# A change to a kernel

A Trainium2 kernel in raw Bass. Each change is traced through the code before it is run; then its result is given, and at the end why.

## The inputs

From the reference program:

~~~python
kernel_name = 'mk_xattn_seq_d2_seqx_r4_a4f9e6'
~~~

The reference program's inputs, by name, type and shape:

~~~text
x: float32 [2, 1024, 256]
ctx_1024: float32 [2, 77, 256]
L0_xattn_Wq: float32 [256, 256]
L0_xattn_bq: float32 [256]
L0_xattn_Wk: float32 [256, 256]
L0_xattn_bk: float32 [256]
L0_xattn_Wv: float32 [256, 256]
L0_xattn_bv: float32 [256]
L1_xattn_sa_in_w: float32 [768, 256]
L1_xattn_sa_in_b: float32 [768]
L1_xattn_sa_out_w: float32 [256, 256]
L1_xattn_sa_out_b: float32 [256]
L1_xattn_ln1_g: float32 [256]
L1_xattn_ln1_b: float32 [256]
L1_xattn_cq_w: float32 [256, 256]
L1_xattn_cq_b: float32 [256]
L1_xattn_ck_w: float32 [256, 256]
L1_xattn_ck_b: float32 [256]
L1_xattn_cv_w: float32 [256, 256]
L1_xattn_cv_b: float32 [256]
L1_xattn_co_w: float32 [256, 256]
L1_xattn_co_b: float32 [256]
L1_xattn_ln2_g: float32 [256]
L1_xattn_ln2_b: float32 [256]
L1_xattn_w1: float32 [1024, 256]
L1_xattn_b1: float32 [1024]
L1_xattn_w2: float32 [256, 1024]
L1_xattn_b2: float32 [256]
L1_xattn_ln3_g: float32 [256]
L1_xattn_ln3_b: float32 [256]
~~~

## The kernel

This version passes the check below. Parts that the changes do not touch are left out, as marked.

~~~python
import itertools
import concourse.bass as bass
from concourse import mybir
from contextlib import ExitStack
FP32 = mybir.dt.float32
F32R = mybir.dt.float32r
ALU = mybir.AluOpType
ACT = mybir.ActivationFunctionType
AX = mybir.AxisListType
BATCH, SEQ, DIM = 2, 1024, 256
HEADS = 16
HD = DIM // HEADS
CTX = 77
TOK = BATCH * SEQ
FF = 1024
EPS = 1e-5
SCALE = HD ** -0.5
P = 128
KC = DIM // P
NT = TOK // P
BLK = 512
NB = TOK // BLK
TPB = BLK // P
QUAD = 4
NG = BATCH * HEADS // QUAD
HALVES = SEQ // BLK
NQ = NG * HALVES
PARTS = 2
PAIR = QUAD // 2
CTXP = CTX + 1
HALF = P // 2
BANDS = [(0, 0), (0, 1), (1, 0)]
SROWS = len(BANDS) * HD
MROWS = SROWS + PARTS
SB = 4
SIDES = 2
C_BQ0, C_BK0, C_SAQ, C_SAK, C_CQ, C_CK, C_G1, C_B1, C_G2, C_B2, C_G3, C_B3, C_F1 = range(0, 26, 2)
B_V0, B_VS, B_SO, B_CV, B_CO, B_F2 = range(6)
PER = {"proj_q0": 2, "proj_k0": 2, "proj_kc": 2, "vals_c": 4, "t_ln1": 2, "proj_q1": 2,
       "proj_k1": 2, "vals_s": 4, "t_a1": 2, "out_1": 4, "t_ln2": 2, "proj_q2": 2,
       "t_a2": 2, "out_2": 4, "t_ln3": 2, "up": 8, "down": 4}
def block_of(stage, tb, first=0, count=None):
    return [(stage, tb, i) for i in range(first, first + (count or PER[stage]))]
def chunks(i, *stages, tb):
    return [(stage, tb, i) for stage in stages]
def one_in_two(first, work):
    return {first + 2 * n: [w] for n, w in enumerate(work)}
UNDER_A0 = {
# ... lines 49 to 92 left out
CHORES = ("x1", "stats", "norm", "load", "keys", "stack", "pads", "values")
class Attention:
    def __init__(self, index, key_tiles, keys, lead, rows_ahead, rows_at, buffers, under):
        self.name = f"a{index}"
        self.kt = key_tiles
        self.keys = keys
        self.steps = NQ * key_tiles
        self.last = self.steps + 3
        self.whole = key_tiles > 1
# ... lines 102 to 107 left out
        self.before = [("max", self.name, u) for u in range(lead)]
# ... lines 109 to 111 left out
    def units_of(self, t):
        n = self.units // self.kt
        return range(self.lead + t * n, min(self.lead + (t + 1) * n, NQ * self.units))
    def side(self, t):
        q, kt = divmod(t, self.kt)
        n = self.units // self.kt
        work = [((i + 1) * QUAD // n - 1, ("max", self.name, u)) for i, u in enumerate(self.units_of(t))]
        if kt == self.rows_at and q + self.rows_ahead < NQ:
            work.append((2, ("rows", self.name, q + self.rows_ahead)))
        if t >= 2 and (t - 2) % self.kt == self.kt - 1 and (t - 2) // self.kt < NQ:
            work.append((3, ("out", self.name, (t - 2) // self.kt)))
        more = [w for w in self.under.get(t, []) if w[0] not in CHORES]
        work += [(min(i, QUAD - 1) if len(more) > 1 else 2, w) for i, w in enumerate(more)]
        return sorted(work, key=lambda w: w[0])
    def stacks_at(self, t):
        at = {g: HALVES * self.kt * (g - self.buffers + 1) for g in range(self.buffers, NG)}
        for k in range(NQ // BATCH * self.kt):
            for w in self.products(k):
                for g in range(QUAD + 2 * w[2], QUAD + 2 * w[2] + 2) if w[0][:5] == "proj_" else []:
                    at[g] = max(at[g], k)
        return [g for g, k in at.items() if t == k]
    def products(self, t):
        return [w for w in self.under.get(t, []) if w[0] in PER]
    def chores(self, t):
        return [w for w in self.under.get(t, []) if w[0] in CHORES]
A0 = Attention(0, 1, CTX, lead=6, rows_ahead=2, rows_at=0, buffers=4, under=UNDER_A0)
A1 = Attention(1, SEQ // P, P, lead=22, rows_ahead=1, rows_at=6, buffers=3, under=UNDER_A1)
A2 = Attention(2, 1, CTX, lead=6, rows_ahead=2, rows_at=0, buffers=4, under=UNDER_A2)
A1.t0 = A0.steps
A2.t0 = A0.steps + A1.steps
ATT = {att.name: att for att in (A0, A1, A2)}
AFTER_GROUP = {("a1", 0): (A0, 5), ("a1", 1): (A0, 6), ("a1", 2): (A0, 7), ("a2", "keys"): (A1, 5),
               ("a2", 0): (A1, 5), ("a2", 1): (A1, 6), ("a2", 2): (A1, 6), ("a2", 3): (A1, 7)}
BEFORE_A0 = [("proj_k0", 0), ("proj_q0", 0), ("keys", "a0"), ("proj_q0", 1), ("stack", "a0", 0), ("vals_c", 0),
             ("values", "a0", 0), ("stack", "a0", 1), ("proj_q0", 2), ("stack", "a0", 2), ("proj_q0", 3),
             ("side", A0, 0, len(A0.before)), ("stack", "a0", 3)]
BEFORE_A1 = [("stack", "a1", 0), ("stack", "a1", 1), ("vals_s", 0), ("x1", 2), ("vals_s", 1), ("x1", 3),
             ("stack", "a1", 2), ("norm", 0, 2), ("side", A1, 0, 2), ("t_ln1", 2),
             ("norm", 0, 3), ("side", A1, 2, 4), ("t_ln1", 3)]
SPREAD = [(stage, tb, i, 1) for stage, tb in (("proj_q1", 2), ("proj_k1", 2), ("proj_q1", 3), ("proj_k1", 3))
          for i in range(KC)]
BEFORE_A1 += [w for i, chunk in enumerate(SPREAD) for w in (("side", A1, 2 * i + 4, 2 * i + 6), chunk)]
BEFORE_A1 += [("values", "a1", 0), ("side", A1, 2 * len(SPREAD) + 4, len(A1.before)), ("vals_s", 2), ("vals_s", 3),
              ("proj_kc", 0)]
BEFORE_A2 = []
# ... lines 157 to 159 left out
PLAN = [(BEFORE_A0, A0), (BEFORE_A1, A1), (BEFORE_A2, A2), (AFTER_A2, None)]
def last_half(tb):
    return (tb // HALVES) * (NQ // BATCH) + (QUAD - 1) * HALVES + tb % HALVES
def xattn_kernel(nc, xT_d, x_d, cT_d, ident_d, cols_d, rows_d, wq0, wk0, wv0, sa_w, so_w,
                 cqw, ckw, cvw, cow, w1, w2, out):
    q_parts = nc.dram_tensor("q_parts", [3, PARTS, BATCH * DIM, SEQ], FP32).ap()
    k_parts = nc.dram_tensor("k_parts", [PARTS, BATCH * DIM, SEQ], FP32).ap()
    c_parts = nc.dram_tensor("c_parts", [2, PARTS, DIM, BATCH * CTXP], FP32).ap()
    ctx = ExitStack()
    with ctx:
        def sb(name, shape, dt=FP32):
            return ctx.enter_context(nc.sbuf_tensor(name, shape, dt))
        def sem(name):
            return ctx.enter_context(nc.semaphore(name))
        fm = sb("fm", [P, KC, TOK])
        X = sb("X", [P, NT, DIM])
        A = sb("A", [P, NT, DIM])
        V = sb("V", [P, NG, SEQ // P, QUAD * HD])
        w_1 = V[:, 0:NG // 2].rearrange("p a b c -> p (a b c)").rearrange("p (k f) -> p k f", k=KC)
        w_2 = V[:, NG // 2:NG].rearrange("p a b c -> p (a b c)").rearrange("p (k f) -> p k f", k=FF // P)
        early = sb("early", [P, KC, 10 * DIM])
        w_q0, w_k0, w_v0, w_cq, w_ck, w_cv, w_so = [early[:, :, n * DIM:(n + 1) * DIM] for n in range(7)]
        w_sa = early[:, :, 7 * DIM:10 * DIM]
        w_co = sb("w_co", [P, KC, DIM])
        ctxT = sb("ctxT", [P, KC, BATCH, CTXP])
        Vc = sb("Vc", [P, 2, BATCH, DIM])
        stacks = sb("stacks", [P, A1.buffers, 2, PAIR, SEQ], F32R)
        Kst = [stacks[:, n, 0] for n in range(A1.buffers)]
        Kc = Kst[2].rearrange("p n t -> p (n t)")[:, 0:HEADS // 2 * BATCH * CTXP] \
            .rearrange("p (n t) -> p n t", n=HEADS // 2)
        Qst = [stacks[:, n, 1] for n in range(A1.buffers)]
        QST = {"a0": [Qst[0], Kst[0], Qst[1], Qst[2]], "a1": Qst, "a2": [Qst[2], Qst[0], Kst[0], Qst[1]]}
        Vst = sb("Vst", [P, 2, A1.kt, QUAD, 32])
        prob = sb("prob", [P, 2, QUAD, BLK])
        hid = [prob[:, :, :, :].rearrange("p a h t -> p (a h t)").rearrange("p (f t) -> p f t", f=FF // P),
               early[:, :, :].rearrange("p k n -> p (k n)")[:, 0:FF // P * BLK]
               .rearrange("p (f t) -> p f t", f=FF // P)]
        pvT = sb("pvT", [P, 2, BLK])
        split = sb("split", [P, SB, PARTS, BLK], F32R)
        mrow = sb("mrow", [TPB * PARTS * QUAD, 2, P], F32R)
        nm = sb("nm", [P, 2, 2, TPB, QUAD])
        na = sb("na", [P, 2, QUAD, TPB])
        mp = sb("mp", [P, 2, P], F32R)
        rden = sb("rden", [P, 2, TPB, QUAD])
        spacer = sb("spacer", [P, 16])
        zeros = sb("zeros", [HD, BLK])
        ident = sb("ident", [P, P])
        cols = sb("cols", [P, 32])
        bc = sb("bc", [P, 6, DIM])
        stats = sb("stats", [P, NT, 6])
        mv = sb("mv", [P, NT, 2])
        rstd = sb("rstd", [P, NT])
        nexp = sb("nexp", [P, NT])
        SM = ctx.enter_context(nc.psum_tensor("SM", [P, 4, BLK], FP32))
        ST = ctx.enter_context(nc.psum_tensor("ST", [P, 3, BLK], FP32))
        PV = ctx.enter_context(nc.psum_tensor("PV", [P, BLK], FP32))
        ring = [ST[:, 0, :], ST[:, 1, :], ST[:, 2, :], PV[:, :]]
        def side_bank(att, w):
            k = (PLACE[w] - SIDE_0[att.name]) % SIDES
            return SM[:, k * 2:(k + 1) * 2, :].rearrange("p n c -> p (n c)")
        def values_of(t):
            b, i = divmod(t, SEQ // P)
            return V[:, b * QUAD:(b + 1) * QUAD, i, :]
# ... lines 223 to 232 left out
        pool_step = sem("pool_step")
        pad_ready = sem("pad_ready")
# ... lines 235 to 262 left out
        keys_in = sem("keys_in")
        stack_in = {att.name: [sem(f"{att.name}_stack{n}") for n in range(att.buffers)]
                    for att in (A0, A1, A2)}
        BEFORE = {"a1": "a0", "a2": "a1"}
        LAST_CHUNK = {"a0": "proj_q0", "a1": "proj_k1", "a2": "proj_q2"}
        QP = {"a0": q_parts[0], "a1": q_parts[1], "a2": q_parts[2]}
        KP = {"a0": c_parts[0], "a1": k_parts, "a2": c_parts[1]}
        VC = {"a0": Vc[:, 0], "a2": Vc[:, 1]}
        SPLITS = {
# ... lines 272 to 278 left out
        GAINS = {"t_ln1": (C_G1, C_B1), "t_ln2": (C_G2, C_B2), "t_ln3": (C_G3, C_B3)}
        READER = {"vals_c": v_ready, "vals_s": v_ready, "out_1": x_added[1], "out_2": x_added[2], "down": x_added[3],
                  "up": hid_ready}
        READ, PLACE, CHUNK = {}, {}, {}
        ring_order, counts, SIDE_0, RING_END = [], {}, {}, {}
        def enlist_side(att, w):
            PLACE[w] = counts["side"]
            counts["side"] += 1
            READ[w] = (side_read, counts["side"])
            if w[0] in SPLITS:
                CHUNK[w] = len(CHUNK)
        counts["side"] = 0
        for between, att in PLAN:
# ... lines 292 to 312 left out
        def side_in_bank(w):
            return side_done, PLACE[w] + 1
# ... lines 315 to 329 left out
        def width_of(w):
            return BLK if SPLITS[w[0]][3] == "x" else BATCH * CTXP
        def stored(eng, w):
            for k in range(SB):
                if n := len(range(k, CHUNK[w] + 1, SB)):
                    eng.wait_ge(parts_stored[k], 16 * n)
        block = ctx.enter_context(nc.Block())
        @block.sync
        def _(sp):
            def load(tile, src, done):
                sp.dma_start(tile, src.rearrange("(k p) n -> p k n", p=P)).then_inc(done, 16)
            for b in range(BATCH):
                load(ctxT[:, :, b, 0:CTX], cT_d[:, b * CTX:(b + 1) * CTX], in_k0)
# ... lines 343 to 353 left out
            def late_load(what):
                if what < NB:
                    tokens = slice(what * TPB, (what + 1) * TPB)
                    sp.dma_start(X[:, tokens, :], x_d.rearrange("(t p) d -> p t d", p=P)[:, tokens, :]) \
                      .then_inc(in_x, 16)
                else:
                    tile, src = ((w_sa, sa_w), (w_so, so_w), (w_cq, cqw), (w_co, cow))[what - NB]
                    load(tile[:, :, :], src, in_w)
            def store_parts(w):
                stage, tb, mc = w
                n, width = CHUNK[w], width_of(w)
                if width == BLK:
                    b, c = divmod(tb * BLK, SEQ)
                    dst = SPLITS[stage][4][:, b * DIM + mc * P:b * DIM + (mc + 1) * P, c:c + width]
                else:
                    dst = SPLITS[stage][4][:, mc * P:(mc + 1) * P, :]
                sp.wait_ge(*READ[w])
                sp.dma_start(dst.rearrange("r p t -> p r t"), split[:, n % SB, :, 0:width].bitcast(FP32)) \
                  .then_inc(parts_stored[n % SB], 16)
            def stack(att, g):
                n = g % att.buffers
                if g >= att.buffers:
                    sp.wait_ge(st_done, (att.t0 + (g - att.buffers + 1) * HALVES * att.kt) * QUAD)
                elif (att.name, g) in AFTER_GROUP:
                    old, last = AFTER_GROUP[att.name, g]
                    sp.wait_ge(st_done, (old.t0 + (last + 1) * HALVES * old.kt) * QUAD)
                if g % 2 == 0:
                    stored(sp, (LAST_CHUNK[att.name], 2 * (g // QUAD) + 1, g % QUAD // 2))
                if g == 0:
                    sp.wait_ge(pad_ready, 3 if att is A1 else 1)
                heads = slice(g * QUAD * HD, (g + 1) * QUAD * HD)
                for side in range(2):
                    rows = slice(side * HALF + SROWS, (side + 1) * HALF)
                    sp.dma_start(QST[att.name][n][rows, :, :].bitcast(FP32).rearrange("p n (c t) -> p (n c) t", t=BLK),
                                 zeros[:, :].unsqueeze(1).to_broadcast([HD, PAIR * HALVES, BLK])) \
                      .then_inc(stack_in[att.name][n], 16)
                for band, (kpart, qpart) in enumerate(BANDS):
                    for side in range(2):
                        rows = slice(side * HALF + band * HD, side * HALF + (band + 1) * HD)
                        if att.whole:
                            sp.dma_start(Kst[n][rows, :, :].bitcast(FP32), KP[att.name][kpart, heads, :]
                                         .rearrange("(n s d) t -> s d n t", s=2, d=HD)[side]) \
                              .then_inc(stack_in[att.name][n], 16)
                        sp.dma_start(QST[att.name][n][rows, :, :].bitcast(FP32), QP[att.name][qpart, heads, :]
                                     .rearrange("(n s d) t -> s d n t", s=2, d=HD)[side]) \
                          .then_inc(stack_in[att.name][n], 16)
            def chore(w):
                att = ATT[w[1]] if w[0] in ("keys", "stack") else None
                if w[0] == "keys":
                    if att is A0:
                        stored(sp, ("proj_k0", 0, 1))
                        sp.wait_ge(pad_ready, 1)
                    else:
                        old, last = AFTER_GROUP["a2", "keys"]
                        sp.wait_ge(st_done, (old.t0 + (last + 1) * HALVES * old.kt) * QUAD)
                    for band, (kpart, _qpart) in enumerate(BANDS):
                        for side in range(2):
                            rows = slice(side * HALF + band * HD, side * HALF + (band + 1) * HD)
                            sp.dma_start(Kc[rows, :, :].bitcast(FP32), KP[att.name][kpart]
                                         .rearrange("(n s d) t -> s d n t", s=2, d=HD)[side]) \
                              .then_inc(keys_in, 16)
                elif w[0] == "load":
                    late_load(w[1])
                elif w[0] == "stack":
                    stack(att, w[2])
            def side(w):
                if w[0] == "rows":
                    att, q = ATT[w[1]], w[2]
                    g, j = divmod(q, HALVES)
                    sp.wait_ge(*READ[w])
                    for c in range(QUAD):
                        side, n = divmod(c, PAIR)
                        rows = slice(side * HALF + SROWS, side * HALF + MROWS)
                        sp.dma_start(QST[att.name][g % att.buffers][rows, n, j * BLK:(j + 1) * BLK].bitcast(FP32),
                                     mrow[c * PARTS * TPB:(c + 1) * PARTS * TPB, q % 2, :].bitcast(FP32)) \
                          .then_inc(rows_in[q % 2], 16)
            def between(stages):
                for stage, tb, *more in stages:
                    if stage == "side":
                        for w in tb.before[more[0]:more[1]]:
                            side(w)
                    elif stage in SPLITS:
                        for w in block_of(stage, tb, *more):
                            store_parts(w)
                    elif stage in CHORES:
                        chore((stage, tb, *more))
            def attention(att):
                for t in range(att.last):
                    for _slot, w in att.side(t):
                        side(w)
                    for w in att.products(t):
                        if w[0] in SPLITS:
                            store_parts(w)
                    for w in att.chores(t):
                        chore(w)
                    for g in att.stacks_at(t):
                        stack(att, g)
# ... lines 451 to 453 left out
            attention(A1)
            sp.wait_ge(vst_ready, A1.g0 + NG)
            load(w_1, w1, in_ffn)
            load(w_2, w2, in_ffn)
            between(BEFORE_A2)
            attention(A2)
            for t in range(NT):
                sp.wait_ge(x_added[3], t + 1)
                sp.dma_start(out[t * P:(t + 1) * P, :], X[:, t, :]).then_inc(out_done, 16)
            sp.wait_ge(out_done, 16 * NT)
        @block.tensor
        def _(pe):
            mm = nc.tensor.matmul
            BY_TOKEN = {"vals_s": (w_sa, 2 * DIM), "out_1": (w_so, 0), "out_2": (w_co, 0)}
            def product(w, ps):
                stage, tb, i = w
                if i == 0:
                    pe.wait_ge(*input_of(w))
                if w == ("proj_q1", 0, 0):
                    pe.wait_ge(in_w, 16 * 4)
                if stage in SPLITS:
                    weight, w0, *_r = SPLITS[stage]
                    width = width_of(w)
                    for k in range(KC):
                        src = fm[:, k, tb * BLK:(tb + 1) * BLK] if width == BLK \
                            else ctxT[:, k].rearrange("p b c -> p (b c)")
                        last = mm(ps[:, 0:width], weight[:, k, w0 + i * P:w0 + (i + 1) * P],
                                  src, start=(k == 0), stop=(k == KC - 1))
                elif stage[:2] == "t_":
                    for n in range(TPB):
                        last = nc.tensor.transpose(ps[:, n * P:(n + 1) * P],
                                                   A[:, tb * TPB + n, i * P:(i + 1) * P], ident[:, :])
                elif stage in BY_TOKEN:
                    weight, w0 = BY_TOKEN[stage]
                    t0 = (tb * TPB + i) * P
                    for k in range(KC):
                        last = mm(ps[:, 0:DIM], fm[:, k, t0:t0 + P], weight[:, k, w0:w0 + DIM],
                                  start=(k == 0), stop=(k == KC - 1))
                elif stage == "vals_c":
                    weight, b = (w_v0, w_cv)[i // BATCH], i % BATCH
                    for k in range(KC):
                        last = mm(ps[0:CTX, 0:DIM], ctxT[:, k, b, 0:CTX], weight[:, k, :],
                                  start=(k == 0), stop=(k == KC - 1))
                elif stage == "up":
                    for k in range(KC):
                        last = mm(ps[:, 0:BLK], w_1[:, k, i * P:(i + 1) * P], fm[:, k, tb * BLK:(tb + 1) * BLK],
                                  start=(k == 0), stop=(k == KC - 1))
                else:
                    for f in range(FF // P):
                        last = mm(ps[:, 0:DIM], hid[tb % 2][:, f, i * P:(i + 1) * P], w_2[:, f, :],
                                  start=(f == 0), stop=(f == FF // P - 1))
                return last
            def keys_of(att, g, h, kt):
                n, s = divmod(h, 2)
                rows = slice(s * HALF, (s + 1) * HALF)
                if att.whole:
                    return Kst[g % att.buffers][rows, n, kt * P:(kt + 1) * P]
                b, n0 = g // QUAD, (g % QUAD) * PAIR
                return Kc[rows, n0 + n, b * CTXP:b * CTXP + CTX]
            def side(host, w):
                i, first = PLACE[w], SIDE_0[host.name]
                if i - first >= SIDES:
                    pe.wait_ge(side_read, i - SIDES + 1)
                elif first > 0:
                    pe.wait_ge(side_read, first)
                ps = side_bank(host, w)
                kind = w[0]
                att, which = (ATT[w[1]], w[2]) if kind in ("max", "rows", "out") else (None, None)
                if kind == "max":
                    q, v = divmod(which, att.units)
                    g, j = divmod(q, HALVES)
                    Q = QST[att.name][g % att.buffers]
                    if which == 0 and not att.whole:
                        pe.wait_ge(keys_in, 16 * 2 * len(BANDS) * (1 if att is A0 else 2))
                    if v == 0 and j == 0:
                        pe.wait_ge(stack_in[att.name][g % att.buffers],
                                   16 * 2 * (len(BANDS) * (2 if att.whole else 1) + 1) * (g // att.buffers + 1))
                    if att.whole:
                        tile, n, c = v // 4, v // 2 % 2, v % 2
                        c0 = j * BLK + tile * P
                        for s in range(2):
                            rows = slice(s * HALF, (s + 1) * HALF)
                            last = mm(ps[:, s * BLK:(s + 1) * BLK], Q[rows, n, c0:c0 + P],
                                      Kst[g % att.buffers][rows, n, c * BLK:(c + 1) * BLK], start=True, stop=True)
                    else:
                        b, n0 = g // QUAD, (g % QUAD) * PAIR
                        for tile, n, s in itertools.product(range(2), range(PAIR), range(2)):
                            c0 = j * BLK + (2 * v + tile) * P
                            at = s * BLK + (tile * PAIR + n) * CTXP
                            rows = slice(s * HALF, (s + 1) * HALF)
                            last = mm(ps[:, at:at + CTXP], Q[rows, n, c0:c0 + P],
                                      Kc[rows, n0 + n, b * CTXP:(b + 1) * CTXP], start=True, stop=True)
                elif kind == "rows":
                    if PLACE[w] < A0.lead + 2:
                        pe.wait_ge(in_ident, 16)
                        pe.wait_ge(pad_ready, 2)
                    pe.wait_ge(mp_ready, att.q0 + which + 1)
                    last = nc.tensor.transpose(ps[:, 0:P], mp[:, which % 2, :].bitcast(FP32), ident[:, :])
                elif kind == "out":
                    pe.wait_ge(pv_out, att.q0 + which + 1)
                    for n in range(TPB):
                        last = nc.tensor.transpose(ps[:, n * P:(n + 1) * P],
                                                   pvT[:, which % 2, n * P:(n + 1) * P], ident[:, :])
                else:
                    last = product(w, ps)
                last.then_inc(side_done, 1)
            def between(stages):
                for stage, tb, *more in stages:
                    if stage == "side":
                        for w in tb.before[more[0]:more[1]]:
                            side(tb, w)
                    elif stage in PER:
                        for w in block_of(stage, tb, *more):
                            r = PLACE[w]
                            if r >= len(ring):
                                pe.wait_ge(*READ[ring_order[r - len(ring)]])
                            product(w, ring[r % len(ring)]).then_inc(mm_ready, 1)
            def ring_empty(att):
                for w in ring_order[RING_END[att.name] - len(ring):RING_END[att.name]]:
                    pe.wait_ge(*READ[w])
            def attention(att):
                def scores(t, h):
                    q, kt = divmod(t, att.kt)
                    g, j = divmod(q, HALVES)
                    n = (att.t0 + t) * QUAD + h
                    if kt == 0 and h == 0:
                        pe.wait_ge(rows_in[q % 2], 16 * QUAD * ((att.q0 + q) // 2 + 1))
                    if n >= 3:
                        pe.wait_ge(exp_done, n - 2)
                    rows = slice(h % 2 * HALF, (h % 2 + 1) * HALF)
                    mm(ST[0:att.keys, n % 3, :], keys_of(att, g, h, kt),
                       QST[att.name][g % att.buffers][rows, h // 2, j * BLK:(j + 1) * BLK], start=True, stop=True) \
                        .then_inc(st_done, 1)
                def values(t):
                    q, kt = divmod(t, att.kt)
                    g = q // HALVES
                    if kt == 0:
                        pe.wait_ge(vst_ready, att.g0 + g + 1)
                        if att.q0 + q >= 1:
                            pe.wait_ge(pv_out, att.q0 + q)
                    pe.wait_ge(exp_done, (att.t0 + t + 1) * QUAD)
                    for h in range(QUAD):
                        last = mm(PV[h * 32:(h + 1) * 32, :], Vst[:, g % 2, kt, h, :], prob[:, t % 2, h, :],
                                  start=(kt == 0), stop=(kt == att.kt - 1))
                    last.then_inc(pv_done, 1)
                ring_empty(att)
                pe.wait_ge(pad_ready, 2)
                for t in range(att.last):
                    work = att.side(t)
                    for n in range(PAIR):
                        for h in range(2 * n, 2 * n + 2) if t < att.steps else []:
                            scores(t, h)
                        if n == 1 and 1 <= t <= att.steps:
                            values(t - 1)
                        for slot, w in work:
                            if slot // 2 == n:
                                side(att, w)
            between(BEFORE_A0)
            attention(A0)
            between(BEFORE_A1)
            attention(A1)
            between(BEFORE_A2)
            attention(A2)
            pe.wait_ge(in_ffn, 32)
            between(AFTER_A2)
        @block.scalar
        def _(act):
# ... lines 621 to 624 left out
            def high(w, ps):
                n, width = CHUNK[w], width_of(w)
                c = SPLITS[w[0]][2] + w[2]
                if n >= SB:
                    act.wait_ge(parts_stored[n % SB], 16 * (n // SB))
                act_fn(split[:, n % SB, 0, 0:width], ps[:, 0:width], ACT.Identity, bias=cols[:, c:c + 1]) \
                    .then_inc(high_ready, 1)
            def between(stages):
                for stage, tb, *more in stages:
                    for w in block_of(stage, tb, *more) if stage in PER else []:
                        ps, i = ring[PLACE[w] % len(ring)], w[2]
                        if stage in SPLITS:
                            act.wait_ge(mm_ready, PLACE[w] + 1)
                            high(w, ps)
                        elif stage in ("t_a1", "t_a2"):
                            act.wait_ge(mm_ready, PLACE[w] + 1)
                            act_fn(fm[:, i, tb * BLK:(tb + 1) * BLK], ps, ACT.Copy).then_inc(fm_ready, 1)
                        elif stage in GAINS:
                            gain, bias = GAINS[stage]
                            act.wait_ge(mm_ready, PLACE[w] + 1)
                            act_fn(fm[:, i, tb * BLK:(tb + 1) * BLK], ps, ACT.Identity,
                                   bias=cols[:, bias + i:bias + i + 1],
                                   scale=cols[:, gain + i:gain + i + 1]).then_inc(fm_ready, 1)
                        elif stage == "up":
                            act.wait_ge(mm_ready, PLACE[w] + 1)
                            if i == 0 and tb >= 2:
                                act.wait_ge(mm_ready, PLACE["down", tb - 2, TPB - 1] + 1)
                            act_fn(hid[tb % 2][:, i, :], ps, ACT.Gelu, bias=cols[:, C_F1 + i:C_F1 + i + 1]) \
                                .then_inc(hid_ready, 1)
            def values_out(att, q):
                act.wait_ge(pv_done, att.t0 + (q + 1) * att.kt)
                if q >= 2:
                    act.wait_ge(*side_in_bank(("out", att.name, q - 2)))
                elif att is not A0:
                    act.wait_ge(*side_in_bank(("out", BEFORE[att.name], NQ + q - 2)))
                act_fn(pvT[:, q % 2, :], PV[:, :], ACT.Copy).then_inc(pv_out, 1)
            def attention(att):
                for t in range(att.last):
                    q = t // att.kt - 1 if t % att.kt == 0 and 1 <= t <= att.steps else None
                    if t < att.steps and att.t0 + t >= 2:
                        act.wait_ge(pv_done, att.t0 + t - 1)
                    for pair in range(PAIR):
                        for h in range(2 * pair, 2 * pair + 2) if t < att.steps else []:
                            n = (att.t0 + t) * QUAD + h
                            act.wait_ge(st_done, n + 1)
                            act_fn(prob[0:att.keys, t % 2, h, :], ST[0:att.keys, n % 3, :], ACT.Exp, scale=SCALE) \
                                .then_inc(exp_done, 1)
                        if pair == 1 and q is not None:
                            values_out(att, q)
                        for slot, w in att.side(t):
                            if slot // 2 == pair and w[0] in SPLITS:
                                act.wait_ge(*side_in_bank(w))
                                high(w, side_bank(att, w))
            between(BEFORE_A0)
            act.wait_ge(pad_ready, 2)
            attention(A0)
            between(BEFORE_A1)
            attention(A1)
            between(BEFORE_A2)
            attention(A2)
            between(AFTER_A2)
        @block.vector
        def _(dve):
            vec = nc.vector
            def groups_of(x):
                return x.rearrange("p (g c) -> p g c", g=QUAD)
# ... lines 691 to 717 left out
            def statistics(n, tb):
                for i in range(TPB):
                    t = tb * TPB + i
                    if n == 0:
                        dve.wait_ge(x1_ready, t + 1)
                    else:
                        dve.wait_ge(*READ[f"out_{n}", tb, i])
                    vec.bn_stats(stats[:, t, :], X[:, t, :]).then_inc(stat_ready, 1)
                for t in range(tb * TPB, (tb + 1) * TPB):
                    dve.wait_ge(stat_ready, n * NT + t + 1)
                    vec.bn_aggr(mv[:, t, :], stats[:, t, :]).then_inc(mv_ready, 1)
            def chore(w):
                if w[0] == "x1":
# ... lines 731 to 733 left out
                    for t in range(tb * TPB, (tb + 1) * TPB):
                        vec.tensor_tensor(X[:, t, :], X[:, t, :], A[:, t, :], ALU.add).then_inc(x1_ready, 1)
                    statistics(0, tb)
                elif w[0] == "stats":
                    statistics(w[1], w[2])
                elif w[0] == "norm":
                    n, tb = w[1], w[2]
                    dve.wait_ge(rstd_ready, n * NB + tb + 1)
                    for t in range(tb * TPB, (tb + 1) * TPB):
                        vec.tensor_scalar(A[:, t, :], X[:, t, :], mv[:, t, 0:1], rstd[:, t:t + 1],
                                          ALU.subtract, ALU.mult).then_inc(norm_ready, 1)
            def side(host, w):
                ps = side_bank(host, w)
                kind = w[0]
                att, which = (ATT[w[1]], w[2]) if kind in ("max", "rows", "out") else (None, None)
                if kind == "max":
                    q, v = divmod(which, att.units)
                    if v == 0 and att.q0 + q >= 2:
                        dve.wait_ge(mp_ready, att.q0 + q - 1)
                    dve.wait_ge(*side_in_bank(w))
                    if att.whole:
                        tile, n, c = v // 4, v // 2 % 2, v % 2
                        ins = vec.tensor_reduce(nm[:, q % 2, c, tile, 2 * n:2 * n + 2],
                                                ps.rearrange("p (s k) -> p s k", s=2), AX.X, ALU.max, negate=True)
                    else:
                        ins = vec.tensor_reduce(nm[:, q % 2, 0, 2 * v:2 * v + 2, :]
                                                .rearrange("p i (n s) -> p s (i n)", s=2),
                                                ps.rearrange("p (s k) -> p s k", s=2)[:, :, 0:2 * PAIR * CTXP]
                                                .rearrange("p s (m k) -> p s m k", k=CTXP),
                                                AX.X, ALU.max, negate=True)
                elif kind == "rows":
                    if (att.q0 + which) // 2:
                        dve.wait_ge(rows_in[which % 2], 16 * QUAD * ((att.q0 + which) // 2))
                    dve.wait_ge(*side_in_bank(w))
                    ins = vec.tensor_copy(mrow[:, which % 2, :], ps[0:TPB * PARTS * QUAD, 0:P])
                elif kind == "out":
                    g, j = divmod(which, HALVES)
                    heads = ps[:, 0:BLK].rearrange("p (i h c) -> p i h c", i=TPB, h=QUAD)
                    dve.wait_ge(*side_in_bank(w))
                    vec.reciprocal(rden[:, which % 2], heads[:, :, :, HD:HD + 1].rearrange("p i h c -> p i (h c)")) \
                        .then_inc(rd_done, 1)
                    dve.wait_ge(rd_done, att.q0 + which + 1)
                    b, h0 = g // QUAD, (g % QUAD) * QUAD
                    t0 = b * (SEQ // P) + j * TPB
                    dst = A[:, t0:t0 + TPB, h0 * HD:(h0 + QUAD) * HD].rearrange("p i (h d) -> p i h d", h=QUAD)
                    ins = vec.tensor_tensor(dst, heads[:, :, :, 0:HD],
                                            rden[:, which % 2].unsqueeze(3).to_broadcast([P, TPB, QUAD, HD]),
                                            ALU.mult)
                else:
                    dve.wait_ge(*side_in_bank(w))
                    ins = read_out(w, ps)
                ins.then_inc(side_read, 1)
                if kind == "max" and v == att.units - 1:
                    halves = [nm[:, q % 2, c].rearrange("p i (n s) -> p s n i", s=2) for c in range(2)]
                    dve.wait_ge(*READ[w])
                    by_side = na[:, q % 2].rearrange("p (s n) i -> p s n i", s=2)
                    if att.whole:
                        ins = vec.tensor_tensor(by_side, halves[0], halves[1], ALU.min)
                    else:
                        ins = vec.tensor_copy(by_side, halves[0])
                    ins.then_inc(max_ready, 1)
            def between(stages):
                for stage, tb, *more in stages:
                    if stage == "side":
                        for w in tb.before[more[0]:more[1]]:
                            side(tb, w)
                    elif stage in CHORES:
                        chore((stage, tb, *more))
                    elif stage in SPLITS or stage in READER and stage != "up":
                        for w in block_of(stage, tb, *more):
                            dve.wait_ge(mm_ready, PLACE[w] + 1)
                            read_out(w, ring[PLACE[w] % len(ring)]).then_inc(READ[w][0], 1)
                        if stage in ("out_1", "out_2"):
                            statistics(int(stage[-1]), tb)
            def attention(att):
                for t in range(att.last):
                    for _slot, w in att.side(t):
                        side(att, w)
                    for w in att.chores(t):
                        chore(w)
            dve.wait_ge(in_k0, 16 * 3)
            vec.tensor_copy(ctxT[:, :, :, CTX:CTXP], ctxT[:, :, :, CTX - 1:CTX]).then_inc(ctx_padded, 1)
            dve.wait_ge(in_cols, 16)
            between(BEFORE_A0)
            attention(A0)
            between(BEFORE_A1)
            attention(A1)
            between(BEFORE_A2)
            attention(A2)
            between(AFTER_A2)
        @block.gpsimd
        def _(pool):
            gp = nc.gpsimd
            steps = [0]
            used = [0]
            def step(ins):
                ins.then_inc(pool_step, 1)
                steps[0] += 1
                pool.wait_ge(pool_step, steps[0])
            def space():
                used[0] += 1
                return gp.memset(spacer[:, used[0]:used[0] + 1], 0.0)
            def ones(n):
                for s in range(2):
                    step(gp.memset(Kst[n][s * HALF + 32:(s + 1) * HALF, :, :].bitcast(FP32), 1.0))
                space().then_inc(pad_ready, 1)
            step(gp.memset(zeros[:, :], 0.0))
            ones(2)
            step(gp.memset(Vst[:, :, :, :, :], 0.0))
            step(gp.memset(Vst[:, :, :, :, HD:HD + 1], 1.0))
            step(gp.memset(prob[64:P, :, :, :], 0.0))
            step(gp.memset(mp[:, :, :].bitcast(FP32), 0.0))
            step(gp.memset(nexp[:, :], -0.5))
            ones(1)
            def stationary(att, g):
                if g >= 2:
                    pool.wait_ge(pv_done, att.t0 + (g - 1) * HALVES * att.kt)
                elif att is not A0:
                    old = ATT[BEFORE[att.name]]
                    pool.wait_ge(pv_done, old.t0 + (NG - 1 + g) * HALVES * old.kt)
                    if att is A2:
                        step(space())
                        step(gp.memset(Vst[64:P, g % 2, 0, :, :], 0.0))
                        step(gp.memset(Vst[0:CTX, g % 2, 0, :, HD:HD + 1], 1.0))
                if att is A0 and g == 0:
                    pool.wait_ge(v_ready, PER["vals_c"])
                if att.whole:
                    if g % QUAD == 0:
                        pool.wait_ge(*READ["vals_s", 2 * (g // QUAD) + 1, TPB - 1])
                    gp.tensor_copy(Vst[:, g % 2, :, :, 0:HD], V[:, g].rearrange("p k (h d) -> p k h d", h=QUAD)) \
                        .then_inc(vst_ready, 1)
                else:
                    b, h0 = g // QUAD, (g % QUAD) * QUAD
                    src = VC[att.name][0:CTX, b, h0 * HD:(h0 + QUAD) * HD]
                    gp.tensor_copy(Vst[0:CTX, g % 2, 0, :, 0:HD], src.rearrange("p (h d) -> p h d", h=QUAD)) \
                        .then_inc(vst_ready, 1)
            def pads():
                old, last = AFTER_GROUP["a1", 0]
                pool.wait_ge(st_done, (old.t0 + (last + 1) * HALVES * old.kt) * QUAD)
                step(space())
                ones(0)
            def side(w):
                if w[0] != "max" or w[2] % ATT[w[1]].units != ATT[w[1]].units - 1:
                    return
                q = w[2] // ATT[w[1]].units
                n = ATT[w[1]].q0 + q
                pool.wait_ge(max_ready, n + 1)
                if q >= 2:
                    pool.wait_ge(*side_in_bank(("rows", w[1], q - 2)))
                elif w[1] in BEFORE:
                    pool.wait_ge(*side_in_bank(("rows", BEFORE[w[1]], NQ + q - 2)))
                a, m = na[:, q % 2], mp[:, q % 2, 0:TPB * PARTS * QUAD].rearrange("p (c r i) -> p c r i", c=QUAD, r=PARTS)
                gp.tensor_copy(m[:, :, 0, :], a).then_inc(mp_high, 1)
                pool.wait_ge(mp_high, n + 1)
                gp.tensor_tensor(m[:, :, 1, :], a, m[:, :, 0, :].bitcast(FP32), ALU.subtract).then_inc(mp_ready, 1)
            def rsqrt(n, tb):
                pool.wait_ge(mv_ready, n * NT + (tb + 1) * TPB)
                a = rstd[:, tb * TPB:(tb + 1) * TPB]
                gp.tensor_scalar(a, mv[:, tb * TPB:(tb + 1) * TPB, 1], EPS, None, ALU.add).then_inc(var_ready, 1)
                pool.wait_ge(var_ready, n * NB + tb + 1)
                gp.tensor_tensor(a, a, nexp[:, 0:TPB], ALU.pow).then_inc(rstd_ready, 1)
            def add_bias(n, tb):
                pool.wait_ge(norm_ready, n * NT + (tb + 1) * TPB)
                for t in range(tb * TPB, (tb + 1) * TPB):
                    ins = gp.tensor_tensor(X[:, t, :], X[:, t, :], bc[:, (B_SO, B_CO, B_F2)[n], :], ALU.add)
                ins.then_inc(bias_added, 1)
            def chore(w):
                if w[0] == "pads":
                    pads()
                elif w[0] == "values":
                    stationary(ATT[w[1]], w[2])
                elif w[0] in ("x1", "stats"):
                    rsqrt(0 if w[0] == "x1" else w[1], w[-1])
            def between(stages):
                for stage, tb, *more in stages:
                    if stage == "side":
                        for w in tb.before[more[0]:more[1]]:
                            side(w)
                    elif stage in CHORES:
                        chore((stage, tb, *more))
                        if stage == "norm":
                            add_bias(tb, *more)
                    elif stage in ("out_1", "out_2"):
                        rsqrt(int(stage[-1]), tb)
            def attention(att):
                for t in range(att.last):
                    q, kt = divmod(t, att.kt)
                    if kt == 0 and q % 2 == 0 and q // 2 + 1 < NG:
                        stationary(att, q // 2 + 1)
                    for _slot, w in att.side(t):
                        side(w)
                    for w in att.chores(t):
                        chore(w)
                    for w in att.chores(t - 1):
                        if w[0] == "norm":
                            add_bias(w[1], w[2])
# ... lines 930 to 936 left out
def kernel(**inputs):
# ... lines 938 to 950 left out
    rows = _np.stack([L0["bv"], sa_b[2 * DIM:], L1["sa_out_b"], L1["cv_b"], L1["co_b"], L1["b2"]])
# ... lines 952 to 959 left out
    for name, a in arrays:
        a = _np.ascontiguousarray(a)
        feeds[f"in_{name}"] = a
        args.append(nc.dram_tensor(f"in_{name}", a.shape, _mybir.dt.from_np(a.dtype), kind="ExternalInput").ap())
    args.append(nc.dram_tensor("out_0", (TOK, DIM), _mybir.dt.float32, kind="ExternalOutput").ap())
# ... lines 965 to 968 left out
~~~

## The check

Each version is built for the chip and then run in the instruction-level simulator with its race detector on. The run must end, and the outputs must be finite and agree with the reference within bounds. A version can fail by a data race, a semaphore race, a deadlock, NaN or inf, wrong values, a read of memory that it has not written, or a refusal by the build. The simulator fills memory that was never written with NaN and refuses most reads of bytes that still belong to an earlier tile.

## Change 1, to the kernel above

~~~diff
--- before.py
+++ after.py
@@ -140,7 +140,7 @@
 A1.t0 = A0.steps
 A2.t0 = A0.steps + A1.steps
 ATT = {att.name: att for att in (A0, A1, A2)}
-AFTER_GROUP = {("a1", 0): (A0, 5), ("a1", 1): (A0, 6), ("a1", 2): (A0, 7), ("a2", "keys"): (A1, 5),
+AFTER_GROUP = {("a1", 0): (A0, 5), ("a1", 1): (A0, 6), ("a1", 2): (A0, 7), ("a2", "keys"): (A0, 7),
                ("a2", 0): (A1, 5), ("a2", 1): (A1, 6), ("a2", 2): (A1, 6), ("a2", 3): (A1, 7)}
 BEFORE_A0 = [("proj_k0", 0), ("proj_q0", 0), ("keys", "a0"), ("proj_q0", 1), ("stack", "a0", 0), ("vals_c", 0),
              ("values", "a0", 0), ("stack", "a0", 1), ("proj_q0", 2), ("stack", "a0", 2), ("proj_q0", 3),
@@ -185,8 +185,7 @@
         Vc = sb("Vc", [P, 2, BATCH, DIM])
         stacks = sb("stacks", [P, A1.buffers, 2, PAIR, SEQ], F32R)
         Kst = [stacks[:, n, 0] for n in range(A1.buffers)]
-        Kc = Kst[2].rearrange("p n t -> p (n t)")[:, 0:HEADS // 2 * BATCH * CTXP] \
-            .rearrange("p (n t) -> p n t", n=HEADS // 2)
+        Kc = sb("Kc", [P, BATCH, HEADS // 2, 2, CTXP], F32R)
         Qst = [stacks[:, n, 1] for n in range(A1.buffers)]
         QST = {"a0": [Qst[0], Kst[0], Qst[1], Qst[2]], "a1": Qst, "a2": [Qst[2], Qst[0], Kst[0], Qst[1]]}
         Vst = sb("Vst", [P, 2, A1.kt, QUAD, 32])
@@ -380,7 +379,7 @@
                 if g % 2 == 0:
                     stored(sp, (LAST_CHUNK[att.name], 2 * (g // QUAD) + 1, g % QUAD // 2))
                 if g == 0:
-                    sp.wait_ge(pad_ready, 3 if att is A1 else 1)
+                    sp.wait_ge(pad_ready, 4 if att is A1 else 1)
                 heads = slice(g * QUAD * HD, (g + 1) * QUAD * HD)
                 for side in range(2):
                     rows = slice(side * HALF + SROWS, (side + 1) * HALF)
@@ -409,9 +408,11 @@
                     for band, (kpart, _qpart) in enumerate(BANDS):
                         for side in range(2):
                             rows = slice(side * HALF + band * HD, side * HALF + (band + 1) * HD)
-                            sp.dma_start(Kc[rows, :, :].bitcast(FP32), KP[att.name][kpart]
-                                         .rearrange("(n s d) t -> s d n t", s=2, d=HD)[side]) \
-                              .then_inc(keys_in, 16)
+                            for b in range(BATCH):
+                                sp.dma_start(Kc[rows, b, :, side, :].bitcast(FP32),
+                                             KP[att.name][kpart, :, b * CTXP:(b + 1) * CTXP]
+                                             .rearrange("(n s d) t -> s d n t", s=2, d=HD)[side]) \
+                                  .then_inc(keys_in, 16)
                 elif w[0] == "load":
                     late_load(w[1])
                 elif w[0] == "stack":
@@ -509,7 +510,7 @@
                 if att.whole:
                     return Kst[g % att.buffers][rows, n, kt * P:(kt + 1) * P]
                 b, n0 = g // QUAD, (g % QUAD) * PAIR
-                return Kc[rows, n0 + n, b * CTXP:b * CTXP + CTX]
+                return Kc[:, b, n0 + n, s, 0:CTX]
             def side(host, w):
                 i, first = PLACE[w], SIDE_0[host.name]
                 if i - first >= SIDES:
@@ -524,7 +525,7 @@
                     g, j = divmod(q, HALVES)
                     Q = QST[att.name][g % att.buffers]
                     if which == 0 and not att.whole:
-                        pe.wait_ge(keys_in, 16 * 2 * len(BANDS) * (1 if att is A0 else 2))
+                        pe.wait_ge(keys_in, 16 * 2 * BATCH * len(BANDS) * (1 if att is A0 else 2))
                     if v == 0 and j == 0:
                         pe.wait_ge(stack_in[att.name][g % att.buffers],
                                    16 * 2 * (len(BANDS) * (2 if att.whole else 1) + 1) * (g // att.buffers + 1))
@@ -537,12 +538,11 @@
                                       Kst[g % att.buffers][rows, n, c * BLK:(c + 1) * BLK], start=True, stop=True)
                     else:
                         b, n0 = g // QUAD, (g % QUAD) * PAIR
-                        for tile, n, s in itertools.product(range(2), range(PAIR), range(2)):
+                        for tile, n in itertools.product(range(2), range(PAIR)):
                             c0 = j * BLK + (2 * v + tile) * P
-                            at = s * BLK + (tile * PAIR + n) * CTXP
-                            rows = slice(s * HALF, (s + 1) * HALF)
-                            last = mm(ps[:, at:at + CTXP], Q[rows, n, c0:c0 + P],
-                                      Kc[rows, n0 + n, b * CTXP:(b + 1) * CTXP], start=True, stop=True)
+                            at = tile * BLK + n * 2 * CTXP
+                            last = mm(ps[:, at:at + 2 * CTXP], Q[:, n, c0:c0 + P],
+                                      Kc[:, b, n0 + n].rearrange("p s c -> p (s c)"), start=True, stop=True)
                 elif kind == "rows":
                     if PLACE[w] < A0.lead + 2:
                         pe.wait_ge(in_ident, 16)
@@ -580,7 +580,7 @@
                         pe.wait_ge(rows_in[q % 2], 16 * QUAD * ((att.q0 + q) // 2 + 1))
                     if n >= 3:
                         pe.wait_ge(exp_done, n - 2)
-                    rows = slice(h % 2 * HALF, (h % 2 + 1) * HALF)
+                    rows = slice(h % 2 * HALF, (h % 2 + 1) * HALF) if att.whole else slice(0, P)
                     mm(ST[0:att.keys, n % 3, :], keys_of(att, g, h, kt),
                        QST[att.name][g % att.buffers][rows, h // 2, j * BLK:(j + 1) * BLK], start=True, stop=True) \
                         .then_inc(st_done, 1)
@@ -598,16 +598,27 @@
                     last.then_inc(pv_done, 1)
                 ring_empty(att)
                 pe.wait_ge(pad_ready, 2)
+                def score_units(first, count):
+                    for n in range(first, min(first + count, att.steps * QUAD)):
+                        scores(*divmod(n, QUAD))
+                if att.whole:
+                    score_units(0, 3)
                 for t in range(att.last):
                     work = att.side(t)
+                    if att.whole and 1 <= t <= att.steps:
+                        values(t - 1)
                     for n in range(PAIR):
-                        for h in range(2 * n, 2 * n + 2) if t < att.steps else []:
-                            scores(t, h)
-                        if n == 1 and 1 <= t <= att.steps:
-                            values(t - 1)
+                        if att.whole:
+                            score_units(t * QUAD + 3 + 2 * n, 2 - n)
+                        else:
+                            score_units(t * QUAD + 2 * n, 2)
+                            if n == 1 and 1 <= t <= att.steps:
+                                values(t - 1)
                         for slot, w in work:
                             if slot // 2 == n:
                                 side(att, w)
+                    if att.whole:
+                        score_units(t * QUAD + 6, 1)
             between(BEFORE_A0)
             attention(A0)
             between(BEFORE_A1)
@@ -669,7 +680,9 @@
                             act.wait_ge(st_done, n + 1)
                             act_fn(prob[0:att.keys, t % 2, h, :], ST[0:att.keys, n % 3, :], ACT.Exp, scale=SCALE) \
                                 .then_inc(exp_done, 1)
-                        if pair == 1 and q is not None:
+                            if att.whole and h == 2 and q is not None:
+                                values_out(att, q)
+                        if pair == 1 and q is not None and (not att.whole or t >= att.steps):
                             values_out(att, q)
                         for slot, w in att.side(t):
                             if slot // 2 == pair and w[0] in SPLITS:
@@ -756,10 +769,9 @@
                         ins = vec.tensor_reduce(nm[:, q % 2, c, tile, 2 * n:2 * n + 2],
                                                 ps.rearrange("p (s k) -> p s k", s=2), AX.X, ALU.max, negate=True)
                     else:
-                        ins = vec.tensor_reduce(nm[:, q % 2, 0, 2 * v:2 * v + 2, :]
-                                                .rearrange("p i (n s) -> p s (i n)", s=2),
-                                                ps.rearrange("p (s k) -> p s k", s=2)[:, :, 0:2 * PAIR * CTXP]
-                                                .rearrange("p s (m k) -> p s m k", k=CTXP),
+                        ins = vec.tensor_reduce(nm[:, q % 2, 0, 2 * v:2 * v + 2, :],
+                                                ps.rearrange("p (i k) -> p i k", i=2)[:, :, 0:QUAD * CTXP]
+                                                .rearrange("p i (h k) -> p i h k", k=CTXP),
                                                 AX.X, ALU.max, negate=True)
                 elif kind == "rows":
                     if (att.q0 + which) // 2:
@@ -838,13 +850,18 @@
                     step(gp.memset(Kst[n][s * HALF + 32:(s + 1) * HALF, :, :].bitcast(FP32), 1.0))
                 space().then_inc(pad_ready, 1)
             step(gp.memset(zeros[:, :], 0.0))
-            ones(2)
+            step(gp.memset(Kc[:, :, :, :, :].bitcast(FP32), 0.0))
+            for s in range(2):
+                step(gp.memset(Kc[s * HALF + 32:(s + 1) * HALF, :, :, s, :].bitcast(FP32), 1.0))
+            space().then_inc(pad_ready, 1)
             step(gp.memset(Vst[:, :, :, :, :], 0.0))
             step(gp.memset(Vst[:, :, :, :, HD:HD + 1], 1.0))
             step(gp.memset(prob[64:P, :, :, :], 0.0))
             step(gp.memset(mp[:, :, :].bitcast(FP32), 0.0))
             step(gp.memset(nexp[:, :], -0.5))
             ones(1)
+            step(space())
+            ones(2)
             def stationary(att, g):
                 if g >= 2:
                     pool.wait_ge(pv_done, att.t0 + (g - 1) * HALVES * att.kt)
~~~

### Trace

1. The hunks in order.
 - `AFTER_GROUP`: the key reload of a2 waits for A0 group 7, no longer A1 group 5.
 - `Kc`: its own F32R tensor [128, 2, 8, 2, 78] instead of a view of `Kst[2]`.
 - `stack`: a1's first stack waits `pad_ready` 4, not 3.
 - `chore` keys on sync: one DMA per band, side and batch, into the slot of its side; `keys_in` increments double.
 - `keys_of`: all 128 rows, one side slot, 77 columns.
 - `side` max on PE: `keys_in` wait doubled; four matmuls of 156 columns, bank chosen by tile.
 - `scores`: full rows for a0 and a2.
 - PE `attention`: a1 runs scores three units ahead, with values at the head of each step.
 - ScalarE: a1's `values_out` moves to after h == 2.
 - VectorE: new reduce layout for the short attentions.
 - Pool: zeros and ones for `Kc`; `ones(2)` goes to the end.

2. Space, since 9984 bytes per partition are added. fm, X, A and V are 65536; early 20480, w_co 2048, ctxT 1248, Vc 4096: 93408. stacks 49152 and Kc 9984: 152544. Vst 8192, prob 16384, pvT 4096, split 16384: 197600. mrow 1024, nm 256, na 128, mp 1024, rden 128, spacer 64: 200224. zeros 2048, ident 512, cols 128, bc 6144, stats 384, mv 128, rstd and nexp 128: 209696. The Trainium skill's SBUF page gives about 208 KiB usable. About 3 KiB remains, so it fits on the printed tensors. `spacer` has 16 columns: the calls are 3 at start, 1 before `ones(2)`, 2 in `pads`, 2 in a2, so the index tops out at 8.

3. Who writes every byte of `Kc` before a read? `step(gp.memset(Kc[:, :, :, :, :].bitcast(FP32), 0.0))` covers all of it and waits. Then ones go to rows 32..63 of slot 0 and 96..127 of slot 1, each stepped, and only then `pad_ready` becomes 1. Sync's a0 keys wait for `pad_ready` 1 and write rows 0..47 and 64..111 of their own side slot. Rows 48..63 stay one, and the opposite half stays zero. PE waits `keys_in` at `which == 0`: 2 sides, 2 batches, 3 bands make 12 DMAs, 192; the wait is 16*2*2*3 = 192 for a0 and 384 for a2. Exact.

4. Is each full-row product equal to the old half product? Q rows per side: bands 0..47 and zeros 48..63, both sides, so all 128 rows are written under `stack_in`. The other side's 64 rows multiply zeros in `Kc`, all finite. Rows 48 and 49 later get the maximum terms and meet ones; rows 50..63 of Q are zero. Scores for h use slot s = h % 2 and n = h // 2, as Q does. Values match.

5. DMA shapes: destination `Kc[rows, b, :, side, :]` is [16, 8, 78]; the source slice rearranged and indexed by side is d n t = [16, 8, 78]. Partitions come from dim 0 only. Legal.

6. Max layout: `at = tile * BLK + n * 2 * CTXP`, so n=1 ends at 312 columns, inside the 512 of one bank. Within 156 columns s comes first, then the key, so the position is h = 2n+s. The reduce reads [P, 2, 4, 78] and writes `nm[:, q % 2, 0, 2 * v:2 * v + 2, :]`, [P, 2, 4]. `halves` reads the last index as `(n s)`, the same order. The two `start=True` writes in one bank are complete on their own and use separate columns, and first_mm clears bits and not data, as the Trainium skill's PSUM page states. Closes.

7. `pad_ready`: Kc gives 1, `ones(1)` gives 2, `ones(2)` gives 3, `pads` gives 4. PE and ScalarE wait for 2, which still follows the prob and mp memsets. a1's first stack waits for 4, so `Kst[0..2]` all hold ones before the bands at rows 32..47 overwrite them; stacks 1 and 2 follow on the same queue. QST of a0 and a2 holds `Kst[0]` but never `Kst[2]`, so `ones(2)` beside a0 touches nothing in use.

8. Does the a2 key reload overwrite live a0 keys? It waits st_done (0 + 8*2*1)*4 = 64, all A0 scores. Every a0 max precedes its scores on PE through rows, and matmuls complete in program order. No A1 instruction reads `Kc`. Closes.

9. Does the reload read `c_parts[1]` before `proj_kc` is stored? The else branch has no `stored` call, before or after. Its place is in the left-out `UNDER_A1`, which the diff leaves alone. If it stands near the old bound (step 96), sync has already waited in `side` for rows of q=12 at step 94, which needs PE and ScalarE to have got to about step 93. ScalarE's `high` for a later chunk waits `parts_stored` of the chunk four earlier, and a `store_parts` on sync waits for that chunk's reader. The lost wait adds only about two steps of progress to that. The printed lines do not show the exact place, so some risk remains, with no shown fault.

10. a1 score coverage: before the loop, units 0, 1, 2. Step 0: 3, 4, then 5, then 6. Step t: 4t+3, 4t+4, 4t+5, 4t+6. The last is bounded by `att.steps * QUAD` = 512, so step 127 issues 511 and nothing more. Each unit once, in order, so st_done keeps its meaning. For a0, units 4t..4t+3 as before.

11. Does the lookahead deadlock or overwrite ST? Unit n waits exp_done n-2, which frees bank n % 3. At step t, `values(t - 1)` needs exps through 4t-1, whose scores were issued by step t-1. Unit 4t+4 needs exp 4t+1; ScalarE's pair-0 `high` comes after that exp and needs a side which PE issues right after 4t+4. Unit 4t+5 needs exp 4t+2, after that `high`. Unit 4t+6 needs exp 4t+3, before the pair-1 `high`. No cycle.

12. First unit of the next q: at step 8q+7, unit 4t+4 waits `rows_in` for q+1. The transpose is at step 8q+6, slot 2, already issued; VectorE and sync need no side of step 8q+7 for it. A sync stack at an earlier step waits for scores issued ahead of it. The pre-loop units come after `ring_empty(att)`, so ST is free of the ring.

13. `values_out` at step 8q after h=2: the score of unit 32q+2 was issued at step 8q-1, and `values(8q-1)` heads PE's step 8q, so `pv_done` t0+8q arrives. PE's unit 32q+6 needs exp 32q+3, after `values_out`, which waits on nothing later. `values(8q)` at step 8q+1 still waits `pv_out`, so PV is not overwritten while read. At t = 128 there is no h loop; the `t >= att.steps` arm performs the last copy. Sixteen copies, once each.

14. prob reuse: exps of step t wait pv_done t0+t-1, that is `values(t - 2)`, issued at the head of step t-1. Ordered.

15. No failure follows from the printed lines. The riskiest new access is the a2 key DMA into `Kc`, closed against a0's reads by the st_done wait of 64; its DRAM source rests on unseen placement, and a data race there would be the likeliest way to be wrong. The forecast is a pass.

Verdict before the run: it passes the check (chance of passing: 79 in 100).

### Result

The version passed the check. It also gave the right result on a Trainium2 chip.

## Why change 1 passed

A near version failed with a data race:

~~~text
RaceCondition: Serialization hazard (Pool instruction with Q7 core 2 writing SBUF partitions 32-47 then Pool instruction with Q7 core 0 writing SBUF partitions 32-47): the earlier instruction is Pool instruction #17 and engine Pool is only synchronized with Pool instructions through #16 when the current instruction issues; two Q7 cores both reading, or both writing, the same 16 SBUF partitions at the same time can corrupt data and hang the Pool engine (seen on trn2 hardware). Make the Pool engine wait for the earlier instruction's completion before it issues the current one.
Earlier instruction:
[cut]
~~~

From that version to this one:

~~~diff
--- before.py
+++ after.py
@@ -861,4 +861,5 @@
             step(gp.memset(nexp[:, :], -0.5))
             ones(1)
+            step(space())
             ones(2)
             def stationary(att, g):
~~~

The fragile place is Pool's start-up: `ones(2)` now comes after `ones(1)`, in the near version directly after it. `ones(n)` ends with `space().then_inc(pad_ready, 1)`, which goes around `step`, so Pool does not wait for it. That memset covers all 128 partitions from 0, so core 2 writes 32-47. `ones(2)` opens with a memset of `Kst[n][s * HALF + 32:(s + 1) * HALF, :, :]`, which starts at partition 32, so core 0 writes 32-47.

The near version lacks only `step(space())` between them. Its message names exactly that: core 2, then core 0, writing 32-47, with Pool synchronized one instruction short. The ids likely stand for the `spacer` memset and the first `Kst[2]` memset; the second is cut off.

The added memset starts at 0 like the unwaited one, so each core keeps its partitions and its own order. Its `pool_step` wait then covers both. The deciding rule, about two cores on the same 16 partitions, comes from the message. The GPSIMD page adds that consecutive Pool instructions are no barrier between cores.

Before the change, `ones(2)` was followed by a `Vst` memset from partition 0, and `ones(1)` came after stepped memsets. `pads` already has `step(space())` before `ones(0)`. The last `space()` of the start-up is followed by a `Vst` copy from partition 0.

The trace in hindsight. The trace closed the scheduling risks (steps 10 to 14) but missed the place the near version broke. Step 2 counted "1 before `ones(2)`" only as a spacer column, and step 7 asked only whether `ones(2)` "touches nothing in use"; neither looked at the unwaited `space()` just before, or at Pool's core map. The sums 209696, 192, 312, 64 and 511 recount. Step 9 rested on the left-out `UNDER_A1`, and its "about two steps" was an estimate; the pass settles for the simulator that the a2 key reload raced with nothing in this schedule. The chip gave the right result too.

To carry over. When Pool memsets are added or moved, check each unwaited Pool instruction against the next one's start partition: if the starts differ, different Q7 cores can write the same 16 partitions unless Pool first waits.
